# A change to a kernel

A Trainium2 kernel in raw Bass. Each change is traced through the code before it is run; then its result is given, and at the end why.

## The inputs

From the reference program:

~~~python
kernel_name = 'mk_seq_preln_d1_jaxref_r8_e2c8a8'
~~~

The reference program's inputs, by name, type and shape:

~~~text
L0_attn_x: float32 [8, 256, 128]
L0_attn_Wqkv: float32 [3072, 128]
L0_attn_bqkv: float32 [3072]
L0_attn_Wout: float32 [128, 1024]
L0_attn_bout: float32 [128]
L0_attn_rel_k_emb: float32 [129, 64]
L0_attn_rel_v_emb: float32 [129, 64]
L0_attn_alphas_raw: float32 [3, 16]
L0_ffn_base_w: float32 [128, 128]
L0_ffn_base_b: float32 [128]
L0_ffn_lora_A: float32 [128, 8]
L0_ffn_lora_B: float32 [8, 8, 128]
L0_ffn_router_w: float32 [8, 128]
L0_ffn_router_b: float32 [8]
~~~

## The kernel

This version passes the check below. Parts that the changes do not touch are left out, as marked.

~~~python
import numpy as np
import concourse.bass as bass
from concourse import mybir
from contextlib import ExitStack
def preln_attention_ffn(nc: bass.Bass, x_d, wqkv_d, bqkv_d, wout_d, bout_d, relk_d, relv_d, relvc_d, alphas_d,
                        wffn_d, bffn_d, lorab_d, out_d):
    f32, bf16 = mybir.dt.float32, mybir.dt.bfloat16
    ALU, ACT = mybir.AluOpType, mybir.ActivationFunctionType
    AX = mybir.AxisListType
    B, N, DIM = x_d.shape
    P = 128
    VOCAB, DH = relv_d.shape
    MAXREL = (VOCAB - 1) // 2
    NP = wqkv_d.shape[1] // (3 * P)
    ORDER = alphas_d.shape[1] // NP
# ... lines 16 to 18 left out
    E_ = 8
    R_ = lorab_d.shape[0] // E_
    SCALING = 16 / R_
    EPS = 1e-5
    T = N // P
    TILES = B * T
    PAIRS = B * NP
    HEADS = 2 * PAIRS
# ... lines 27 to 29 left out
    WIN = 192
    FILL = MAXREL - 1
    DYN = P + FILL
    ROW = 2 * DYN + P
    LEFT = MAXREL
    AROW = 2 * WIN + 2 * MAXREL
    FFN = DIM + E_ + R_
    DRING = 4
    band_d = [nc.dram_tensor(f"band_scratch{i}", (P, 2 * ROW), f32).ap() for i in range(2)]
    diag_d = [nc.dram_tensor(f"diag_scratch{i}", (P, AROW), f32).ap() for i in range(DRING)]
    ctx = ExitStack()
    with ctx:
        def sb(name, shape, dt=f32):
            return ctx.enter_context(nc.sbuf_tensor(name, shape, dt))
        def sem(name):
            return ctx.enter_context(nc.semaphore(name))
        ident = sb("ident", [P, P])
        ones = sb("ones", [P, P])
        mask = sb("mask", [P, 2, T, MAXREL])
# ... lines 49 to 51 left out
        relv = sb("relv", [P, T, DH])
        edge = sb("edge", [P, T, DH])
        clipv = sb("clipv", [P, DH])
# ... lines 55 to 62 left out
        bout = sb("bout", [P, DIM])
        wffn = sb("wffn", [P, FFN])
        bffn = sb("bffn", [P, FFN])
# ... lines 66 to 68 left out
        mv = sb("mv", [P, TILES, 2])
        std = sb("std", [P, TILES])
        rstd = sb("rstd", [P, TILES])
# ... lines 72 to 75 left out
        v_sb = [sb(f"v_sb{i}", [P, T, P]) for i in range(2)]
# ... lines 77 to 86 left out
        a_sb = [sb(f"a_sb{i}", [P, T, N]) for i in range(3)]
        aT = [sb(f"aT{i}", [P, 2, T, N]) for i in range(4)]
        clip = [sb(f"clip{i}", [P, 2, T, MAXREL]) for i in range(2)]
        diag = [sb(f"diag{i}", [P, 2, T, P]) for i in range(2)]
        diagT = [sb(f"diagT{i}", [P, 2, T, P]) for i in range(2)]
        r1T = [sb(f"r1T{i}", [P, N]) for i in range(3)]
        r2T = [sb(f"r2T{i}", [P, N]) for i in range(2)]
        r3T = [sb(f"r3T{i}", [P, N]) for i in range(2)]
        rows = [sb(f"rows{i}", [P, 2, T, P]) for i in range(2)]
# ... lines 96 to 101 stand in the diff
        ginv = sb("ginv", [P, TILES])
        gbf = sb("gbf", [P, TILES, E_], bf16)
        z_sb = sb("z_sb", [P, TILES, E_, R_])
        zT = sb("zT", [P, B, P])
        def pb(name):
            return ctx.enter_context(nc.psum_tensor(name, [P, 512], f32))
        ps_qk, ps_p0, ps_p1, ps_s0, ps_s1, ps_a, ps_d, ps_y = (
# ... lines 109 to 118 stand in the diff
        made, scratch_zero = sem("made"), sem("scratch_zero")
        relk_done, cols_done, relv_done = sem("relk_done"), sem("cols_done"), sem("relv_done")
        alpha_exp, alpha_done, wk_done = sem("alpha_exp"), sem("alpha_done"), sem("wk_done")
        dve_p, row_stats, var_done, std_done = sem("dve_p"), sem("row_stats"), sem("var_done"), sem("std_done")
        xn_done, xnT_ready, xnT_saved = sem("xn_done"), sem("xnT_ready"), sem("xnT_saved")
        qk_ready, qk_saved, q0_ready = sem("qk_ready"), sem("qk_saved"), sem("q0_ready")
        p_ready, band_saved, band_filled = sem("p_ready"), sem("band_saved"), sem("band_filled")
        band_out = [sem(f"band_out{i}") for i in range(4)]
        skew_in = [sem(f"skew_in{i}") for i in range(4)]
        s_ready, s_saved, s_added = sem("s_ready"), sem("s_saved"), sem("s_added")
        top_step, nmax_done = sem("top_step"), sem("nmax_done")
        limit_done, ramp_done, pen_added = sem("limit_done"), sem("ramp_done"), sem("pen_added")
        exp_done, rinv_done, normed = sem("exp_done"), sem("rinv_done"), sem("normed")
        diag_out = [sem(f"diag_out{i}") for i in range(DRING)]
        diag_in = [sem(f"diag_in{i}") for i in range(DRING)]
        t_ready, t_saved = sem("t_ready"), sem("t_saved")
        g_ready, g_saved, clipped = sem("g_ready"), sem("g_saved"), sem("clipped")
        v_ready, v_saved = sem("v_ready"), sem("v_saved")
# ... lines 137 to 145 stand in the diff
        by_done, warmed = sem("by_done"), sem("warmed")
        out_sent = sem("out_sent")
        block = ctx.enter_context(nc.Block())
        def on(p):
            return 0 <= p < PAIRS
        def past(p):
            return min(p + 1, PAIRS)
        def reach(eng, semaphore, value):
            if value > 0:
                eng.wait_ge(semaphore, value)
        def ring(eng, semaphores, i):
# ... lines 157 to 163 stand in the diff
        def _(sp):
            for g in range(GROUPS):
                sp.dma_start(x_sb[:, 4 * g:4 * g + 4, :], x_d[2 * g:2 * g + 2].rearrange("b (t p) d -> p (b t) d", p=P)
# ... lines 167 to 169 left out
            sp.dma_start(wqkv[:, 2:NP, :], wqkv_d[:, 2 * 3 * P:].rearrange("p (h c) -> p h c", h=NP - 2)).then_inc(w_in2, 16)
            sp.wait_ge(made, MADE)
# ... lines 172 to 239 left out
        def _(pool):
            nc.gpsimd.memset(ones[:], 1.0).then_inc(made, 1)
            nc.gpsimd.memset(zeros[:], 0.0).then_inc(made, 1)
            pool.wait_ge(made, 2)
            nc.gpsimd.affine_select(out=ident[:], in_=ones[:], compare_op=ALU.is_equal, fill=0.0, base=0,
                                    pattern=[[-1, P]], channel_multiplier=1).then_inc(made, 1)
            for h in range(2):
                nc.gpsimd.affine_select(out=mask[:, h, 0, :], in_=ones[:, 0:MAXREL], compare_op=ALU.is_ge, fill=0.0,
                                        base=-1, pattern=[[1, MAXREL]], channel_multiplier=-1).then_inc(made, 1)
                nc.gpsimd.affine_select(out=mask[:, h, 1, :], in_=ones[:, 0:MAXREL], compare_op=ALU.is_ge, fill=0.0,
                                        base=-1 - MAXREL, pattern=[[-1, MAXREL]], channel_multiplier=1).then_inc(made, 1)
            pool.wait_ge(made, 7)
# ... lines 252 to 257 stand in the diff
                pool.wait_ge(s_saved, g + 1)
                near = bass.AP(s_sb[g % 4][:].tensor, 0, [[T * N, P], [N + MAXREL, T], [1, WIN]])
                nc.gpsimd.tensor_tensor(near, near, skew[p % 2][:, g % 2, :, :], ALU.add).then_inc(s_added, 1)
            def negative_max(g):
                pool.wait_ge(top_step, 14 * g + 2)
                reach(pool, exp_done, T * (g - 1))
                nc.gpsimd.tensor_scalar(nmax[g % 2][:], top8[g % 2][:, :, 0], -1.0, 1.0, ALU.mult,
                                        ALU.mult).then_inc(nmax_done, 1)
            def scale_limit(g):
                pool.wait_ge(top_step, 14 * (g + 1))
                reach(pool, ramp_done, T * (g - 1))
                nc.gpsimd.tensor_scalar(limit[g % 2][:], top8[g % 2][:, :, TOPK - 1], STEEP, 1.0, ALU.mult,
                                        ALU.mult).then_inc(limit_done, 1)
# ... lines 271 to 275 left out
            def add_penalty(g):
                pool.wait_ge(ramp_done, T * (g + 1))
                nc.gpsimd.tensor_tensor(s_sb[g % 4][:], s_sb[g % 4][:], pen[g % 2][:], ALU.subtract).then_inc(pen_added, 1)
            def normalise(g):
                pool.wait_ge(rinv_done, g + 1)
                for t in range(T):
                    nc.gpsimd.tensor_scalar(a_sb[g % 3][:, t, :], a_sb[g % 3][:, t, :], rinv[g % 2][:, t:t + 1], 1.0,
                                            ALU.mult, ALU.mult).then_inc(normed, 1)
            def clip_block(p):
                pool.wait_ge(t_saved, 2 * p + 2)
                reach(pool, r1_ready, 2 * (p - 1))
                src = bass.AP(aT[p % 4][:].tensor, MAXREL, [[2 * T * N, P], [T * N, 2], [N + MAXREL, T], [1, MAXREL]])
                nc.gpsimd.tensor_tensor(clip[p % 2][:], src, mask[:], ALU.mult).then_inc(clipped, 1)
            def scale_wout(hp, a, e):
                pool.wait_ge(alpha_done, 1)
                pool.wait_ge(wout_in, 16 * 2)
# ... lines 292 to 297 stand in the diff
                if on(q - 2):
                    clip_block(q - 2)
                if on(q):
# ... lines 301 to 308 left out
                    normalise(2 * q - 1)
                if on(q):
                    scale_limit(2 * q)
# ... lines 312 to 317 stand in the diff
                    add_skew(2 * q + 2)
                if 1 <= q <= NP:
# ... lines 320 to 331 stand in the diff
            scale_limit(2 * q - 1)
            clip_block(q - 2)
            negative_max(2 * q)
            add_penalty(2 * q - 1)
            add_skew(2 * q + 1)
# ... lines 337 to 348 stand in the diff
                                        (bqkv[:], bqkv_d.rearrange("p (h c) -> p h c", h=NP), cols_in)):
                act.dma_start(dst, src).then_inc(semaphore, 16)
            act.wait_ge(var_done, 1)
            nc.scalar.activation(std[:, 0:4], mv[:, 0:4, 1], ACT.Sqrt).then_inc(std_done, 1)
            def save_xnT(g):
                act.wait_ge(xnT_ready, g + 1)
                nc.scalar.copy(xnT[:, g * 4 * P:(g + 1) * 4 * P], ps_y[:]).then_inc(xnT_saved, 1)
            def save_aT(g):
# ... lines 357 to 359 left out
                nc.scalar.copy(aT[p % 4][:, g % 2, :, :].rearrange("p c n -> p (c n)"), ps_a[:]).then_inc(t_saved, 1)
# ... lines 361 to 375 left out
            def save_queries(p):
                hp = p % NP
# ... lines 378 to 389 left out
            def save_band(p):
                for h in range(2):
                    ring(act, band_out, 2 * p + h - 4)
                    act.wait_ge(p_ready, 2 * p + h + 1)
                    nc.scalar.copy(band[p % 2][:, h, FILL:FILL + 2 * P], ps_p[h][:, 0:2 * P]).then_inc(band_saved, 1)
            def save_scores(p):
                for h in range(2):
                    act.wait_ge(s_ready, 2 * p + h + 1)
                    reach(act, exp_done, T * (2 * p + h - 3))
                    nc.scalar.copy(s_sb[(2 * p + h) % 4][:].rearrange("p t n -> p (t n)"), ps_s[h][:]).then_inc(s_saved, 1)
            def save_diagonals(p):
                act.wait_ge(g_ready, p + 1)
                reach(act, r1_ready, 2 * (p - 1))
                nc.scalar.copy(diagT[p % 2][:].rearrange("p h t n -> p (h t n)"), ps_d[:]).then_inc(g_saved, 1)
            def save_values(p):
# ... lines 405 to 416 stand in the diff
                reach(act, proj_done, p - 1)
                nc.scalar.copy(r2T[p % 2][:], ps_r2[:, 0:N]).then_inc(r2_saved, 1)
            def save_third(p):
                act.wait_ge(r3_ready, 2 * p + 2)
                reach(act, proj_done, p - 1)
                nc.scalar.copy(r3T[p % 2][:], ps_r3[:, 0:N]).then_inc(r3_saved, 1)
            def save_rows(q):
                i = q - 2
                a, e = (0 if on(q - 2) else 1), (2 if on(q - 3) else 1)
                act.wait_ge(rows_ready, i + 1)
                reach(act, r2_ready, 2 * (i - 1))
# ... lines 428 to 433 stand in the diff
                if on(q + 3):
                    save_queries(q + 3)
# ... lines 436 to 440 left out
                if on(q - 2):
                    save_diagonals(q - 2)
# ... lines 443 to 446 left out
                if on(q - 3):
                    save_second(q - 3)
# ... lines 449 to 455 stand in the diff
                    save_aT(2 * q - 1)
# ... lines 457 to 467 stand in the diff
            def save_zT(i, a, e):
                act.wait_ge(zT_ready, i + 1)
# ... lines 470 to 475 left out
            nc.scalar.activation(std[:, 4:TILES], mv[:, 4:TILES, 1], ACT.Sqrt).then_inc(std_done, 1)
# ... lines 477 to 483 left out
            act.wait_ge(relv_done, 2 * T + 1)
            for q in range(0, PAIRS):
# ... lines 486 to 526 stand in the diff
        def _(dve):
            steps = [0]
            def own(ins):
                steps[0] += 1
                ins.then_inc(dve_p, 1)
                dve.wait_ge(dve_p, steps[0])
            def moments(a, e):
                for i in range(a, e):
                    if i % 4 == 0:
                        dve.wait_ge(x_in[i // 4], 16)
                    nc.vector.bn_stats(stats[:, i, :], x_sb[:, i, :]).then_inc(row_stats, 1)
                for i in range(a, e):
                    dve.wait_ge(row_stats, a + i + 1)
# ... lines 540 to 595 left out
            def row_moments(b):
                n = 2 * TILES + 2 * T * b
                dve.wait_ge(y_done, b + 1)
                for t in range(T):
                    nc.vector.bn_stats(stats[:, T * b + t, :], y_sb[:, T * b + t, :]).then_inc(row_stats, 1)
                for t in range(T):
                    dve.wait_ge(row_stats, n + t + 1)
                    nc.vector.bn_aggr(mv[:, T * b + t, :], stats[:, T * b + t, :]).then_inc(row_stats, 1)
            def mask_last(g):
                dve.wait_ge(top_step, STEPS * (g + 1))
                dve.wait_ge(pen_added, g - 1)
                for t in range(T):
                    own(nc.vector.tensor_scalar(pen[g % 2][:, t, :], s_sb[g % 4][:, t, :], top8[g % 2][:, t, TOPK - 1:TOPK],
                                                PENALTY, ALU.is_lt, ALU.mult))
                nc.vector.tensor_tensor(s_sb[g % 4][:], s_sb[g % 4][:], pen[g % 2][:], ALU.subtract).then_inc(pen_added, 1)
            def normalise_last(g):
                dve.wait_ge(rinv_done, g + 1)
# ... lines 613 to 644 stand in the diff
                    dve.wait_ge(l_ready, T * i + t + 1)
                    nc.vector.tensor_tensor(o_sb[:, T * a + t:T * e:T, :],
                                            ps_l[T * i + t][:, 0:(e - a) * DIM].rearrange("p (i d) -> p i d", d=DIM),
                                            y_sb[:, T * a + t:T * e:T, :], ALU.add).then_inc(o_done, 1)
            for g in range(HEADS):
                top(g)
                if g == 0:
                    dve.wait_ge(alpha_exp, 1)
# ... lines 653 to 685 stand in the diff
            mm, transpose = nc.tensor.matmul, nc.tensor.transpose
            def normal_columns(g):
                pe.wait_ge(xn_done, 4 * (g + 1))
                reach(pe, xnT_saved, g)
                for i in range(4):
                    last = transpose(ps_y[:, i * P:(i + 1) * P], xn[:, 4 * g + i, :], ident[:])
                last.then_inc(xnT_ready, 1)
            def attention_columns(g):
                pe.wait_ge(normed, T * (g + 1))
                reach(pe, t_saved, g)
                for c in range(T):
                    for t in range(T):
                        last = transpose(ps_a[:, c * N + t * P:c * N + (t + 1) * P],
                                         a_sb[g % 3][:, t, c * P:(c + 1) * P], ident[:])
                last.then_inc(t_ready, 1)
            def queries_and_keys(p):
                b, hp = divmod(p, NP)
# ... lines 703 to 715 left out
            def values(p):
                b, hp = divmod(p, NP)
                pe.wait_ge(qk_saved, 2 * past(p + 4))
                reach(pe, v_saved, p)
                for c in range(T):
                    last = mm(ps_v[:, c * P:(c + 1) * P], xnT[:, b * N + c * P:b * N + (c + 1) * P],
                              wqkv[:, hp, 2 * P:3 * P], start=True, stop=True)
                last.then_inc(v_ready, 1)
            def relative_keys(p):
# ... lines 725 to 729 left out
                for t in range(T):
                    for h in range(2):
                        d = slice(h * DH, (h + 1) * DH)
                        last = mm(ps_p[h][:, t * P:(t + 1) * P], q_sb[p % 3][d, t * P:(t + 1) * P], relkt[d, t, :],
                                  start=True, stop=True)
                        if t == T - 1:
                            last.then_inc(p_ready, 1)
            def scores(p):
                pe.wait_ge(qk_saved, 2 * p + 2)
                reach(pe, s_saved, 2 * p)
                for t in range(T):
                    for h in range(2):
                        d = slice(h * DH, (h + 1) * DH)
                        last = mm(ps_s[h][:, t * N:(t + 1) * N], q_sb[p % 3][d, t * P:(t + 1) * P], k_sb[p % 3][d, :],
                                  start=True, stop=True)
                        if t == T - 1:
                            last.then_inc(s_ready, 1)
# ... lines 747 to 774 stand in the diff
                        d = slice(h * DH, (h + 1) * DH)
# ... lines 776 to 804 stand in the diff
            def powers_back(q):
                pe.wait_ge(r1_saved, 2 * past(q - 2))
                reach(pe, r2_saved, q - 2)
                for i, r in ((0, r1T[(q - 2) % 3]), (1, r2T[(q - 3) % 2])):
                    if on(q - 2 - i):
                        for t in range(T):
# ... lines 811 to 817 stand in the diff
                    relative_keys(q + 2)
                if on(q + 1):
# ... lines 820 to 822 left out
                if on(q - 2):
                    diagonal_columns(q - 2)
                if on(q - 3):
                    second_power(q - 3)
                if on(q - 4):
                    third_power(q - 4)
                if on(q - 2):
                    first_power(q - 2)
                if on(q - 1):
                    attention_columns(2 * q - 1)
                    values(q - 1)
                if on(q - 4):
# ... lines 835 to 855 stand in the diff
                last.then_inc(zT_ready, 1)
            def experts(i, a, e):
                pe.wait_ge(zT_saved, i + 1)
                for b in range(a, e):
                    for t in range(T):
                        z = slice(t * E_ * R_, (t + 1) * E_ * R_)
                        last = mm(ps_l[T * i + t][:, (b - a) * DIM:(b - a + 1) * DIM], zT[z, b, :], lorab[z, :],
                                  start=True, stop=True)
                        if b == e - 1:
                            last.then_inc(l_ready, 1)
            pe.wait_ge(made, MADE)
# ... lines 867 to 874 left out
            for q in range(0, PAIRS):
                slot(q)
# ... lines 877 to 921 stand in the diff
           L0_attn_rel_v_emb, L0_attn_alphas_raw, L0_ffn_base_w, L0_ffn_base_b, L0_ffn_lora_A, L0_ffn_lora_B,
           L0_ffn_router_w, L0_ffn_router_b):
    import concourse.bacc as bacc
    from concourse.bass_utils import run_bass_kernel_spmd
    f = {k: np.asarray(v) for k, v in dict(
        x=L0_attn_x, wqkv=L0_attn_Wqkv, bqkv=L0_attn_bqkv, wout=L0_attn_Wout, bout=L0_attn_bout,
        relk=L0_attn_rel_k_emb, relv=L0_attn_rel_v_emb, alphas=L0_attn_alphas_raw, bw=L0_ffn_base_w,
# ... lines 929 to 932 left out
    relv = f["relv"][::-1]
# ... lines 934 to 957 left out
~~~

## The check

Each version is built for the chip and then run in the instruction-level simulator with its race detector on. The run must end, and the outputs must be finite and agree with the reference within bounds. A version can fail by a data race, a semaphore race, a deadlock, NaN or inf, wrong values, a read of memory that it has not written, or a refusal by the build. The simulator fills memory that was never written with NaN and refuses most reads of bytes that still belong to an earlier tile.

## Change 1, to the kernel above

~~~diff
--- before.py
+++ after.py
@@ -96,6 +96,9 @@
         y_sb, yn, ynT, o_sb = x_sb, xn, xnT, xn
         ffn = sb("ffn", [P, TILES, FFN])
         warm = sb("warm", [P, 1])
+        halves = sb("halves", [P, T])
+        eps = sb("eps", [P, 1])
+        shift = sb("shift", [P, TILES])
         lmax = sb("lmax", [P, TILES])
         gate = sb("gate", [P, TILES, E_])
         gsum = sb("gsum", [P, TILES])
@@ -109,10 +112,8 @@
             pb(n) for n in ("ps_qk", "ps_p0", "ps_p1", "ps_s0", "ps_s1", "ps_a", "ps_d", "ps_y"))
         ps_p, ps_s = [ps_p0, ps_p1], [ps_s0, ps_s1]
         ps_v, ps_r1, ps_r2, ps_r3, ps_rows = ps_qk, ps_d, ps_p1, ps_p0, ps_d
-        ps_x = [ps_s0, ps_s1, ps_s0, ps_s1, ps_y]
-        ps_f = [ps_s0, ps_s1, ps_s0, ps_s1, ps_s0, ps_s1, ps_s0, ps_p0]
         ps_z = [ps_qk, ps_a, ps_d]
-        ps_l = [ps_s0, ps_s1, ps_qk, ps_a, ps_p0, ps_p1]
+        ps_l = [ps_s0, ps_s1, ps_qk, ps_a, ps_y, ps_p1]
         x_in = [sem(f"x_in{g}") for g in range(TILES // 4)]
         relk_in, cols_in, w_in, w_in2, late_in, wout_in, ffn_in = (
             sem(n) for n in ("relk_in", "cols_in", "w_in", "w_in2", "late_in", "wout_in", "ffn_in"))
@@ -137,9 +138,12 @@
         r1_ready, r2_ready, r3_ready = sem("r1_ready"), sem("r2_ready"), sem("r3_ready")
         r1_saved, r2_saved, r3_saved = sem("r1_saved"), sem("r2_saved"), sem("r3_saved")
         rows_ready, rows_saved = sem("rows_ready"), sem("rows_saved")
-        proj_done, y_done, y_stats = sem("proj_done"), sem("y_done"), sem("y_stats")
-        std2_done, yn_done, ynT_ready, ynT_saved = sem("std2_done"), sem("yn_done"), sem("ynT_ready"), sem("ynT_saved")
-        f_ready, f_saved = sem("f_ready"), sem("f_saved")
+        proj_done, y_done, var2_done = sem("proj_done"), sem("y_done"), sem("var2_done")
+        rstd2_done, shift_done, yn_done = sem("rstd2_done"), sem("shift_done"), sem("yn_done")
+        ynT_ready, ynT_saved, layer_ready, layer_saved = (
+            sem(n) for n in ("ynT_ready", "ynT_saved", "layer_ready", "layer_saved"))
+        last_root, last_yn, last_ynT, last_f = sem("last_root"), sem("last_yn"), sem("last_ynT"), sem("last_f")
+        f_ready, f_saved, last_f_saved = sem("f_ready"), sem("f_saved"), sem("last_f_saved")
         lmax_done, gate_exp = sem("lmax_done"), sem("gate_exp")
         z_done, zT_ready, zT_saved = sem("z_done"), sem("zT_ready"), sem("zT_saved")
         l_ready, o_done = sem("l_ready"), sem("o_done")
@@ -157,7 +161,8 @@
             if i >= 0:
                 eng.wait_ge(semaphores[i % len(semaphores)], 16 * (i // len(semaphores) + 1))
         SLOTS = range(-3, PAIRS + 4)
-        MADE = 1 + 1 + 1 + 4 + 1 + 1 + 1
+        MADE = 1 + 1 + 1 + 4 + 1 + 1 + 1 + 1 + 1
+        INSIDE = B - 2
         DONE = TILES - T
         GROUPS = TILES // 4
         @block.sync
@@ -252,6 +257,8 @@
             nc.gpsimd.tensor_scalar(mask[:, :, 1, :], mask[:, :, 1, :], -1.0, 1.0, ALU.mult, ALU.mult).then_inc(made, 1)
             nc.gpsimd.memset(bffn[:, DIM + E_:FFN], 0.0).then_inc(made, 1)
             nc.gpsimd.memset(warm[:], 1.0).then_inc(made, 1)
+            nc.gpsimd.memset(halves[:], -0.5).then_inc(made, 1)
+            nc.gpsimd.memset(eps[:], EPS).then_inc(made, 1)
             def add_skew(g):
                 p = g // 2
                 ring(pool, skew_in, g)
@@ -292,6 +299,31 @@
                 for i in range(a, e):
                     nc.gpsimd.tensor_scalar(wk[:, i, hp, :], wout[:, hp, :], al[:, hp, i:i + 1], 1.0, ALU.mult,
                                             ALU.mult).then_inc(wk_done, 1)
+            def second_variance(b):
+                i = slice(T * b, T * (b + 1))
+                pool.wait_ge(row_stats, 2 * TILES + 2 * T * (b + 1))
+                nc.gpsimd.tensor_scalar(rstd[:, i], mv[:, i, 1], EPS, 1.0, ALU.add, ALU.mult).then_inc(var2_done, 1)
+                nc.gpsimd.tensor_scalar(shift[:, i], mv[:, i, 0], -1.0, 1.0, ALU.mult, ALU.mult).then_inc(var2_done, 1)
+            def second_scale(b):
+                i = slice(T * b, T * (b + 1))
+                pool.wait_ge(var2_done, 2 * (b + 1))
+                nc.gpsimd.tensor_tensor(rstd[:, i], rstd[:, i], halves[:], ALU.pow).then_inc(rstd2_done, 1)
+            def second_normal(b):
+                i = slice(T * b, T * (b + 1))
+                pool.wait_ge(rstd2_done, b + 1)
+                nc.gpsimd.tensor_tensor(shift[:, i], shift[:, i], rstd[:, i], ALU.mult).then_inc(shift_done, 1)
+                pool.wait_ge(shift_done, b + 1)
+                for i in range(T * b, T * (b + 1)):
+                    nc.gpsimd.tensor_scalar(yn[:, i, :], y_sb[:, i, :], rstd[:, i:i + 1], shift[:, i:i + 1], ALU.mult,
+                                            ALU.add).then_inc(yn_done, 1)
+            def second_steps(q):
+                b = q // NP - 1
+                if b >= 0 and q % NP == 5:
+                    second_variance(b)
+                if b >= 0 and q % NP == 6:
+                    second_scale(b)
+                if b >= 0 and q % NP == 7:
+                    second_normal(b)
             def slot(q):
                 if on(q - 1):
                     scale_limit(2 * q - 1)
@@ -312,6 +344,7 @@
                     negative_max(2 * q + 1)
                 if 1 <= q <= NP:
                     scale_wout(q - 1, 0, 2)
+                second_steps(q)
                 if on(q):
                     add_penalty(2 * q)
                 if on(q + 1):
@@ -320,12 +353,9 @@
                     scale_wout(q - 1, 2, ORDER)
                 if on(q):
                     normalise(2 * q)
-            def add_base(i, a, e):
-                pool.wait_ge(f_saved, e // T)
-                if i == 2:
-                    pool.wait_ge(z_done, 1)
-                pool.wait_ge(y_done, e // T)
+            def add_base(a, e):
                 nc.gpsimd.tensor_tensor(y_sb[:, a:e, :], y_sb[:, a:e, :], ffn[:, a:e, 0:DIM], ALU.add).then_inc(by_done, 1)
+            pool.wait_ge(made, MADE)
             for q in range(-3, PAIRS - 1):
                 slot(q)
             q = PAIRS - 1
@@ -337,12 +367,17 @@
             normalise(2 * q - 1)
             scale_limit(2 * q)
             negative_max(2 * q + 1)
+            second_steps(q)
             add_penalty(2 * q)
             normalise(2 * q)
             clip_block(q - 1)
             clip_block(q)
-            for i, (a, e) in enumerate(((0, 4), (4, 8), (8, DONE), (DONE, TILES))):
-                add_base(i, a, e)
+            pool.wait_ge(normed, T * HEADS)
+            for i, (a, e) in enumerate(((0, T * INSIDE // 2), (T * INSIDE // 2, T * INSIDE), (T * INSIDE, DONE))):
+                pool.wait_ge(f_saved, i + 1)
+                add_base(a, e)
+            pool.wait_ge(last_f_saved, 1)
+            add_base(DONE, TILES)
         @block.scalar
         def _(act):
             for dst, src, semaphore in ((relk[0:DH, :], relk_d, relk_in), (relk[DH:P, :], relk_d, relk_in),
@@ -405,12 +440,12 @@
                 act.wait_ge(v_ready, p + 1)
                 reach(act, r1_ready, 2 * (p - 1))
                 nc.scalar.copy(v_sb[p % 2][:].rearrange("p t d -> p (t d)"), ps_v[:, 0:N]).then_inc(v_saved, 1)
-            def save_first(p):
+            def save_first(p, r1):
                 hp = p % NP
                 act.wait_ge(r1_ready, 2 * p + 2)
                 reach(act, proj_done, p - 2)
                 for t in range(T):
-                    nc.scalar.activation(r1T[p % 3][:, t * P:(t + 1) * P], ps_r1[:, t * P:(t + 1) * P], ACT.Identity,
+                    nc.scalar.activation(r1T[p % 3][:, t * P:(t + 1) * P], r1[:, t * P:(t + 1) * P], ACT.Identity,
                                          bias=rcol[:, hp, t:t + 1], scale=1.0).then_inc(r1_saved, 1)
             def save_second(p):
                 act.wait_ge(r2_ready, 2 * p + 2)
@@ -428,6 +463,22 @@
                 reach(act, r3_ready, 2 * (i - 2))
                 nc.scalar.copy(rows[i % 2][:, a:e, :, :].rearrange("p r t d -> p (r t d)"),
                                ps_rows[:, a * N:e * N]).then_inc(rows_saved, 1)
+            def save_rows_of(r, i, count):
+                act.wait_ge(rows_ready, count)
+                nc.scalar.copy(rows[i][:, r, :, :].rearrange("p t d -> p (t d)"), ps_rows[:, r * N:(r + 1) * N]
+                               ).then_inc(rows_saved, 1)
+            def save_ynT(b):
+                act.wait_ge(ynT_ready, b + 1)
+                nc.scalar.copy(ynT[:, T * b * P:T * (b + 1) * P], ps_p0[:, N:2 * N]).then_inc(ynT_saved, 1)
+            def save_layer(b, t):
+                act.wait_ge(layer_ready, T * b + t + 1)
+                nc.scalar.copy(ffn[:, T * b + t, :], ps_p1[:, N:N + FFN]).then_inc(layer_saved, 1)
+            def second_steps(q):
+                b = q // NP - 2
+                if 0 <= b < INSIDE and q % NP == 0:
+                    save_ynT(b)
+                if 0 <= b < INSIDE and q % NP in (1, 2):
+                    save_layer(b, q % NP - 1)
             def slot(q):
                 if on(q - 1):
                     ramp(2 * q - 1)
@@ -449,7 +500,8 @@
                 if on(q - 4):
                     save_third(q - 4)
                 if on(q - 2):
-                    save_first(q - 2)
+                    save_first(q - 2, ps_r1)
+                second_steps(q)
                 if on(q):
                     exponent(2 * q)
                 if on(q - 1):
@@ -457,11 +509,6 @@
                     save_values(q - 1)
                 if on(q - 2):
                     save_rows(q)
-            def root(a, e):
-                nc.scalar.activation(std[:, a:e], mv[:, a:e, 1], ACT.Sqrt).then_inc(std2_done, 1)
-            def save_ynT(g, a, e):
-                act.wait_ge(ynT_ready, g + 1)
-                nc.scalar.copy(ynT[:, a * P:e * P], ps_x[g][:, 0:(e - a) * P]).then_inc(ynT_saved, 1)
             def gate_weights(i, a, e):
                 act.wait_ge(lmax_done, i + 1)
                 nc.scalar.activation(gate[:, a:e, :], gate[:, a:e, :], ACT.Exp).then_inc(gate_exp, 1)
@@ -486,41 +533,40 @@
                 slot(q)
                 if 0 <= q < GROUPS - 1:
                     save_xnT(q + 1)
-                if q == PAIRS - 2:
-                    act.wait_ge(y_stats, 1)
-                    root(0, DONE)
+            save_values(PAIRS - 1)
+            save_ynT(INSIDE)
             q = PAIRS
+            save_diagonals(q - 2)
             save_aT(2 * q - 2)
             exponent(2 * q - 1)
-            save_diagonals(q - 2)
             save_second(q - 3)
             save_third(q - 4)
-            save_values(q - 1)
+            save_first(q - 2, ps_r1)
+            save_rows(q)
             save_aT(2 * q - 1)
-            save_first(q - 2)
-            save_ynT(0, 0, 4)
-            save_ynT(1, 4, 8)
-            save_rows(q)
-            save_diagonals(q - 1)
             save_second(q - 2)
-            save_first(q - 1)
-            save_ynT(2, 8, 12)
-            save_ynT(3, 12, DONE)
-            save_third(q - 3)
-            save_rows(q + 1)
-            save_second(q - 1)
-            save_third(q - 2)
-            save_rows(q + 2)
-            save_third(q - 1)
             gate_weights(0, 0, DONE)
             nc.scalar.activation(warm[:, 0:1], warm[:, 0:1], ACT.Sqrt).then_inc(warmed, 1)
+            save_third(q - 3)
+            act.wait_ge(r3_ready, 2 * (q - 3))
+            save_rows_of(1, (q - 1) % 2, q)
+            save_third(q - 2)
+            save_diagonals(q - 1)
+            save_first(q - 1, ps_s1)
+            act.wait_ge(r2_ready, 2 * (q - 2))
+            save_rows_of(0, (q - 1) % 2, q + 1)
             save_zT(0, 0, 4)
+            save_second(q - 1)
+            act.wait_ge(r3_ready, 2 * (q - 2))
+            save_rows_of(1, q % 2, q + 2)
             save_zT(1, 4, B - 1)
-            act.wait_ge(y_stats, 2)
-            root(DONE, TILES)
+            save_third(q - 1)
+            act.wait_ge(row_stats, 4 * TILES)
+            nc.scalar.activation(std[:, DONE:TILES], mv[:, DONE:TILES, 1], ACT.Sqrt, bias=eps[:, 0:1]).then_inc(last_root, 1)
             act.wait_ge(warmed, 1)
             nc.scalar.activation(warm[:, 0:1], warm[:, 0:1], ACT.Exp).then_inc(warmed, 1)
-            save_ynT(4, DONE, TILES)
+            act.wait_ge(last_f, T)
+            nc.scalar.copy(ffn[:, DONE:TILES, :].rearrange("p t c -> p (t c)"), ps_p0[:, 0:T * FFN]).then_inc(last_f_saved, 1)
             gate_weights(1, DONE, TILES)
             save_zT(2, B - 1, B)
         @block.vector
@@ -613,32 +659,28 @@
                 for t in range(T):
                     nc.vector.tensor_scalar(a_sb[g % 3][:, t, :], a_sb[g % 3][:, t, :], rinv[g % 2][:, t:t + 1], None,
                                             ALU.mult).then_inc(normed, 1)
-            def second_normal(a, e):
-                for i in range(a, e):
-                    nc.vector.tensor_scalar(yn[:, i, :], y_sb[:, i, :], mv[:, i, 0:1], rstd[:, i:i + 1],
-                                            ALU.subtract, ALU.mult).then_inc(yn_done, 1)
-            def ready_variance(a, e):
-                dve.wait_ge(row_stats, 2 * TILES + 2 * e)
-                nc.vector.tensor_scalar(mv[:, a:e, 1], mv[:, a:e, 1], EPS, None, ALU.add).then_inc(y_stats, 1)
-            def add_layer_bias(b):
-                dve.wait_ge(f_ready, b + 1)
-                nc.vector.tensor_tensor(ffn[:, T * b:T * (b + 1), :],
-                                        ps_f[b][:, 0:T * FFN].rearrange("p (t c) -> p t c", t=T),
+            def add_bias(a, e):
+                dve.wait_ge(layer_saved, e)
+                nc.vector.tensor_tensor(ffn[:, a:e, 0:DIM + E_], ffn[:, a:e, 0:DIM + E_],
+                                        bffn[:, 0:DIM + E_].unsqueeze(1).to_broadcast([P, e - a, DIM + E_]), ALU.add
+                                        ).then_inc(f_saved, 1)
+            def add_layer_bias(a, e):
+                dve.wait_ge(f_ready, 1)
+                nc.vector.tensor_tensor(ffn[:, a:e, :], ps_s0[:, 0:T * FFN].rearrange("p (t c) -> p t c", t=T),
                                         bffn[:].unsqueeze(1).to_broadcast([P, T, FFN]), ALU.add).then_inc(f_saved, 1)
-            def low_rank(i, a, e):
+            def gate_logits(a, e, logits):
+                own(nc.vector.tensor_reduce(lmax[:, a:e], logits, AX.X, ALU.max))
+                nc.vector.tensor_tensor(gate[:, a:e, :], logits, lmax[:, a:e].unsqueeze(2).to_broadcast([P, e - a, E_]),
+                                        ALU.subtract).then_inc(lmax_done, 1)
+            def low_rank(i, a, e, middle):
                 n = e - a
-                dve.wait_ge(f_saved, e // T)
-                own(nc.vector.tensor_reduce(lmax[:, a:e], ffn[:, a:e, DIM:DIM + E_], AX.X, ALU.max))
-                nc.vector.tensor_tensor(gate[:, a:e, :], ffn[:, a:e, DIM:DIM + E_],
-                                        lmax[:, a:e].unsqueeze(2).to_broadcast([P, n, E_]), ALU.subtract).then_inc(lmax_done, 1)
                 dve.wait_ge(gate_exp, i + 1)
                 own(nc.vector.tensor_reduce(gsum[:, a:e], gate[:, a:e, :], AX.X, ALU.add))
                 own(nc.vector.reciprocal(ginv[:, a:e], gsum[:, a:e]))
                 own(nc.vector.tensor_tensor(gbf[:, a:e, :], gate[:, a:e, :],
                                             ginv[:, a:e].unsqueeze(2).to_broadcast([P, n, E_]), ALU.mult))
                 nc.vector.tensor_tensor(z_sb[:, a:e, :, :], gbf[:, a:e, :].unsqueeze(3).to_broadcast([P, n, E_, R_]),
-                                        ffn[:, a:e, DIM + E_:FFN].unsqueeze(2).to_broadcast([P, n, E_, R_]),
-                                        ALU.mult).then_inc(z_done, 1)
+                                        middle.unsqueeze(2).to_broadcast([P, n, E_, R_]), ALU.mult).then_inc(z_done, 1)
             def send_rows(i, a, e):
                 dve.wait_ge(by_done, (2, 3, 4)[i])
                 for t in range(T):
@@ -653,33 +695,34 @@
                     own(nc.vector.tensor_scalar(al[:], al[:], 1.0, None, ALU.add))
                     nc.vector.reciprocal(al[:], al[:]).then_inc(alpha_done, 1)
                 q = g // 2
-                if g == 2 * (PAIRS - 3):
-                    ready_variance(0, DONE)
                 if g % 2 == 0 and q >= NP + 4 and q % NP == 4:
                     add_projection(q // NP - 1)
                     row_moments(q // NP - 1)
             mask_last(HEADS - 1)
-            dve.wait_ge(std2_done, 1)
-            own(nc.vector.reciprocal(rstd[:, 0:DONE], std[:, 0:DONE]))
-            second_normal(0, 4)
+            dve.wait_ge(ffn_in, 64)
+            add_bias(0, T * INSIDE // 2)
             divide(HEADS - 1)
             normalise_last(HEADS - 1)
-            second_normal(4, DONE)
-            dve.wait_ge(ffn_in, 64)
-            for b in range(B - 1):
-                add_layer_bias(b)
-            low_rank(0, 0, DONE)
+            add_bias(T * INSIDE // 2, T * INSIDE)
+            add_layer_bias(T * INSIDE, DONE)
+            dve.wait_ge(f_saved, 3)
+            gate_logits(0, DONE, ffn[:, 0:DONE, DIM:DIM + E_])
+            low_rank(0, 0, DONE, ffn[:, 0:DONE, DIM + E_:FFN])
             add_projection(B - 1)
             row_moments(B - 1)
-            dve.wait_ge(row_stats, 4 * TILES)
-            nc.vector.tensor_scalar(mv[:, DONE:TILES, 1], mv[:, DONE:TILES, 1], EPS, None, ALU.add).then_inc(y_stats, 1)
+            dve.wait_ge(last_root, 1)
+            own(nc.vector.reciprocal(rstd[:, DONE:TILES], std[:, DONE:TILES]))
+            for i in range(DONE, TILES):
+                nc.vector.tensor_scalar(yn[:, i, :], y_sb[:, i, :], mv[:, i, 0:1], rstd[:, i:i + 1],
+                                        ALU.subtract, ALU.mult).then_inc(last_yn, 1)
+            dve.wait_ge(ynT_ready, B)
+            nc.vector.tensor_copy(ynT[:, DONE * P:TILES * P], ps_y[:, 0:T * P]).then_inc(last_ynT, 1)
             send_rows(0, 0, 4)
-            dve.wait_ge(std2_done, 2)
-            own(nc.vector.reciprocal(rstd[:, DONE:TILES], std[:, DONE:TILES]))
-            second_normal(DONE, TILES)
+            dve.wait_ge(last_f, T)
+            last = ps_p0[:, 0:T * FFN].rearrange("p (t c) -> p t c", t=T)
+            gate_logits(DONE, TILES, last[:, :, DIM:DIM + E_])
             send_rows(1, 4, B - 1)
-            add_layer_bias(B - 1)
-            low_rank(1, DONE, TILES)
+            low_rank(1, DONE, TILES, last[:, :, DIM + E_:FFN])
             send_rows(2, B - 1, B)
         @block.tensor
         def _(pe):
@@ -747,28 +790,33 @@
             def diagonal_columns(p):
                 for g in (2 * p, 2 * p + 1):
                     ring(pe, diag_in, g)
-                reach(pe, rows_saved, p)
+                reach(pe, rows_saved, p if p < PAIRS - 1 else p + 1)
                 for h in range(2):
                     for t in range(T):
                         last = transpose(ps_d[:, (h * T + t) * P:(h * T + t + 1) * P], diag[p % 2][:, h, t, :], ident[:])
                 last.then_inc(g_ready, 1)
-            def first_power(p):
+            def value_part(p, r1):
                 pe.wait_ge(v_saved, p + 1)
                 pe.wait_ge(t_saved, 2 * p + 2)
-                pe.wait_ge(g_saved, p + 1)
-                pe.wait_ge(clipped, p + 1)
                 for c in range(T):
                     for h in range(2):
                         d = slice(h * DH, (h + 1) * DH)
-                        mm(ps_r1[d, 0:N], v_sb[p % 2][:, c, d], aT[p % 4][:, h, c, :], start=(c == 0), stop=False)
+                        mm(r1[d, 0:N], v_sb[p % 2][:, c, d], aT[p % 4][:, h, c, :], start=(c == 0), stop=False)
+            def relative_part(p, r1):
+                pe.wait_ge(g_saved, p + 1)
+                pe.wait_ge(clipped, p + 1)
                 for t in range(T):
                     for h in range(2):
                         d = slice(h * DH, (h + 1) * DH)
-                        mm(ps_r1[d, t * P:(t + 1) * P], relv[:, t, :], diagT[p % 2][:, h, t, :], start=False, stop=False)
+                        mm(r1[d, t * P:(t + 1) * P], relv[:, t, :], diagT[p % 2][:, h, t, :], start=False, stop=False)
                 for h in range(2):
                     d = slice(h * DH, (h + 1) * DH)
-                    mm(ps_r1[d, MAXREL:MAXREL + P], clipv[:], clip[p % 2][:, h, :, :].rearrange("p t n -> p (t n)"),
+                    mm(r1[d, MAXREL:MAXREL + P], clipv[:], clip[p % 2][:, h, :, :].rearrange("p t n -> p (t n)"),
                        start=False, stop=True).then_inc(r1_ready, 1)
+            def first_power(p):
+                pe.wait_ge(g_saved, p + 1)
+                value_part(p, ps_r1)
+                relative_part(p, ps_r1)
             def next_power(ps, r, i, p, ready):
                 for c in range(T):
                     for h in range(2):
@@ -776,29 +824,33 @@
                         last = mm(ps[d, 0:N], r[:, i, c, d], aT[p % 4][:, h, c, :], start=(c == 0), stop=(c == T - 1))
                         if c == T - 1:
                             last.then_inc(ready, 1)
-            def project(p):
+            def project(p, parts=range(ORDER)):
                 b, hp = divmod(p, NP)
                 pe.wait_ge(wk_done, ORDER * min(p + 1, NP))
-                pe.wait_ge(r1_saved, 2 * p + 2)
-                pe.wait_ge(r2_saved, p + 1)
-                if hp == 0:
-                    reach(pe, y_done, b)
-                    for t in range(T):
-                        mm(ps_y[:, t * DIM:(t + 1) * DIM], ident[:], bout[:], start=(t == 0), stop=False)
-                for i, r in enumerate((r1T[p % 3], r2T[p % 2], r3T[p % 2])):
-                    if i == 2:
+                for i in parts:
+                    r = (r1T[p % 3], r2T[p % 2], r3T[p % 2])[i]
+                    if i == 0:
+                        pe.wait_ge(r1_saved, 2 * p + 2)
+                        if hp == 0:
+                            reach(pe, y_done, b)
+                            for t in range(T):
+                                mm(ps_y[:, t * DIM:(t + 1) * DIM], ident[:], bout[:], start=(t == 0), stop=False)
+                    elif i == 1:
+                        pe.wait_ge(r2_saved, p + 1)
+                    else:
                         pe.wait_ge(r3_saved, p + 1)
                     for t in range(T):
                         last = mm(ps_y[:, t * DIM:(t + 1) * DIM], r[:, t * P:(t + 1) * P], wk[:, i, hp, :],
                                   start=False, stop=(hp == NP - 1 and i == ORDER - 1 and t == T - 1))
-                last.then_inc(proj_done, 1)
+                    if i == ORDER - 1:
+                        last.then_inc(proj_done, 1)
             def second_power(p):
-                pe.wait_ge(rows_saved, p + 1)
+                pe.wait_ge(rows_saved, p + 1 if p < PAIRS - 1 else p + 2)
                 pe.wait_ge(band_saved, 2 * past(p + 5))
                 reach(pe, r2_saved, p)
                 next_power(ps_r2, rows[p % 2], 0, p, r2_ready)
             def third_power(p):
-                pe.wait_ge(rows_saved, p + 2)
+                pe.wait_ge(rows_saved, p + 2 if p < PAIRS - 1 else p + 3)
                 pe.wait_ge(band_saved, 2 * past(p + 6))
                 reach(pe, r3_saved, p)
                 next_power(ps_r3, rows[(p + 1) % 2], 1, p, r3_ready)
@@ -811,7 +863,30 @@
                             last = transpose(ps_rows[:, (i * T + t) * P:(i * T + t + 1) * P], r[:, t * P:(t + 1) * P],
                                              ident[:])
                 last.then_inc(rows_ready, 1)
+            def power_back(r, source):
+                for t in range(T):
+                    last = transpose(ps_rows[:, (r * T + t) * P:(r * T + t + 1) * P], source[:, t * P:(t + 1) * P], ident[:])
+                last.then_inc(rows_ready, 1)
+            def second_columns(b):
+                pe.wait_ge(yn_done, T * (b + 1))
+                reach(pe, ynT_saved, b)
+                for t in range(T):
+                    last = transpose(ps_p0[:, N + t * P:N + (t + 1) * P], yn[:, T * b + t, :], ident[:])
+                last.then_inc(ynT_ready, 1)
+            def layer(b, t):
+                pe.wait_ge(ffn_in, 64)
+                pe.wait_ge(ynT_saved, b + 1)
+                reach(pe, layer_saved, T * b + t)
+                i = T * b + t
+                mm(ps_p1[:, N:N + FFN], ynT[:, i * P:(i + 1) * P], wffn[:], start=True, stop=True).then_inc(layer_ready, 1)
+            def second_steps(q):
+                b = q // NP - 2
+                if 0 <= b < INSIDE and q % NP == 0:
+                    second_columns(b)
+                if 0 <= b < INSIDE and q % NP in (1, 2):
+                    layer(b, q % NP - 1)
             def slot(q):
+                second_steps(q)
                 if on(q + 3):
                     queries_and_keys(q + 3)
                 if on(q + 2):
@@ -835,21 +910,9 @@
                     project(q - 4)
                 if on(q - 2):
                     powers_back(q)
-            def second_columns(g, a, e):
-                pe.wait_ge(yn_done, e)
-                reach(pe, ynT_saved, g - 1)
-                for i in range(a, e):
-                    last = transpose(ps_x[g][:, (i - a) * P:(i - a + 1) * P], yn[:, i, :], ident[:])
-                last.then_inc(ynT_ready, 1)
-            def layer(b):
-                pe.wait_ge(ynT_saved, 4 if b < B - 1 else 5)
-                reach(pe, f_saved, b - 1)
-                for t in range(T):
-                    i = b * T + t
-                    last = mm(ps_f[b][:, t * FFN:(t + 1) * FFN], ynT[:, i * P:(i + 1) * P], wffn[:], start=True, stop=True)
-                last.then_inc(f_ready, 1)
             def middle_columns(i, a, e):
                 pe.wait_ge(z_done, 1 if e < B else 2)
+                pe.wait_ge((v_saved, t_saved, rows_saved)[i], (PAIRS, HEADS, PAIRS + 2)[i])
                 for b in range(a, e):
                     last = transpose(ps_z[i][:, (b - a) * P:(b - a + 1) * P],
                                      z_sb[:, T * b:T * (b + 1), :, :].rearrange("p t e r -> p (t e r)"), ident[:])
@@ -877,45 +940,60 @@
                 if 0 <= q < GROUPS - 1:
                     normal_columns(q + 1)
             q = PAIRS
-            pe.wait_ge(ffn_in, 64)
+            values(q - 1)
+            second_columns(INSIDE)
+            diagonal_columns(q - 2)
             attention_columns(2 * q - 2)
-            diagonal_columns(q - 2)
             second_power(q - 3)
+            pe.wait_ge(ynT_saved, INSIDE + 1)
+            for t in range(T):
+                i = T * INSIDE + t
+                last = mm(ps_s0[:, t * FFN:(t + 1) * FFN], ynT[:, i * P:(i + 1) * P], wffn[:], start=True, stop=True)
+            last.then_inc(f_ready, 1)
             third_power(q - 4)
-            values(q - 1)
+            first_power(q - 2)
+            project(q - 4)
+            powers_back(q)
             attention_columns(2 * q - 1)
-            first_power(q - 2)
-            second_columns(0, 0, 4)
-            second_columns(1, 4, 8)
-            powers_back(q)
-            project(q - 4)
+            second_power(q - 2)
+            third_power(q - 3)
+            pe.wait_ge(s_saved, HEADS)
+            value_part(q - 1, ps_s1)
+            pe.wait_ge(rows_saved, q - 1)
+            pe.wait_ge(r2_saved, q - 1)
+            power_back(1, r2T[(q - 2) % 2])
+            project(q - 3)
+            third_power(q - 2)
             diagonal_columns(q - 1)
-            second_power(q - 2)
-            first_power(q - 1)
-            second_columns(2, 8, 12)
-            second_columns(3, 12, DONE)
-            third_power(q - 3)
-            layer(0)
-            powers_back(q + 1)
-            project(q - 3)
-            layer(1)
+            project(q - 2, (0, 1))
+            relative_part(q - 1, ps_s1)
+            project(q - 2, (2,))
+            pe.wait_ge(r1_saved, 2 * q)
+            power_back(0, r1T[(q - 1) % 3])
+            middle_columns(0, 0, 4)
             second_power(q - 1)
-            third_power(q - 2)
-            layer(2)
-            powers_back(q + 2)
-            layer(3)
-            layer(4)
+            middle_columns(1, 4, B - 1)
+            pe.wait_ge(r2_saved, q)
+            power_back(1, r2T[(q - 1) % 2])
+            project(q - 1, (0,))
             third_power(q - 1)
-            layer(5)
-            layer(6)
-            project(q - 2)
-            project(q - 1)
-            middle_columns(0, 0, 4)
-            middle_columns(1, 4, B - 1)
+            project(q - 1, (1, 2))
+            pe.wait_ge(f_saved, 3)
             experts(0, 0, 4)
             experts(1, 4, B - 1)
-            second_columns(4, DONE, TILES)
-            layer(B - 1)
+            pe.wait_ge(r3_saved, q)
+            for t in range(T):
+                mm(ps_p0[:, t * FFN:(t + 1) * FFN], ident[:], bffn[:], start=(t == 0), stop=False)
+            pe.wait_ge(last_yn, T)
+            pe.wait_ge(y_done, B)
+            for t in range(T):
+                last = transpose(ps_y[:, t * P:(t + 1) * P], yn[:, DONE + t, :], ident[:])
+            last.then_inc(ynT_ready, 1)
+            pe.wait_ge(last_ynT, 1)
+            for t in range(T):
+                i = DONE + t
+                mm(ps_p0[:, t * FFN:(t + 1) * FFN], ynT[:, i * P:(i + 1) * P], wffn[:], start=False,
+                   stop=(t == T - 1)).then_inc(last_f, 1)
             middle_columns(2, B - 1, B)
             experts(2, B - 1, B)
 def kernel(L0_attn_x, L0_attn_Wqkv, L0_attn_bqkv, L0_attn_Wout, L0_attn_bout, L0_attn_rel_k_emb,
~~~

### Trace

1. The diff, hunk by hunk.
- New SBUF tensors `halves`, `eps`, `shift`. `ps_x` and `ps_f` are removed, and `ps_l[4]` becomes `ps_y`.
- New semaphores `var2_done`, `rstd2_done`, `shift_done`, `layer_*`, `last_*`. `MADE` becomes 12 and `INSIDE = B - 2`.
- Pool: two memsets, a second layer norm (with `ALU.pow`) in the slots, `wait_ge(made, MADE)`, and a new `add_base` tail.
- ACT: `save_ynT` from `ps_p0[:, N:2N]`, `save_layer` from `ps_p1[:, N:N+FFN]`, `save_rows_of`, a new tail.
- DVE: `add_bias`, `gate_logits`, and a last batch read from `ps_p0`.
- PE: `first_power` and `project` are split, `second_steps` opens each slot, and the tail is new.

2. Numbers. The old `ps_f` had 8 entries, so B = 8. A bank of 512 = T·N gives T = 2, N = 256, TILES = 16, DONE = 14, INSIDE = 6. `2T*b` per `row_moments` ends at 4·TILES = 64. DIM = 128. `zT` slices give T·E_·R_ = 128, so R_ = 8 and FFN = 144. N+FFN = 400 ≤ 512. The tests `q % NP == 7` need NP ≥ 8; NP = 8 gives PAIRS = 64, HEADS = 128.

3. `made`. Pool posts 2+1+4+1+1+1+2 = 12, equal to `MADE`. `halves` and `eps` are covered for Pool by the new wait. ACT reads `eps` only after `row_stats` 64, which follows Pool work issued behind that wait.

4. Pool's second norm. For batch b it runs at q = 8(b+1)+5, +6, +7. `row_moments(b)` runs at q = 8(b+1)+4 and ends at 32+4(b+1), the value waited for. For b = 6 the steps fall on q = 61, 62, 63, and the hand-written q = 63 calls `second_steps`. `yn_done` reaches 14 = T(INSIDE+1). `var2_done`, `rstd2_done` and `shift_done` each guard the next read. The `xn` alias behind `yn` was consumed by `normal_columns` long before. On `ALU.pow` on Pool, the Trainium skill does not say, so the question stays open.

5. `ps_p0` upper half. Can `second_columns(b)` at q = 16, 24, …, 56 write while ACT still reads the bank? The Trainium skill, "PSUM — Partial Sum Buffer", states that two engines on one bank and quadrant collide even on disjoint columns. ACT's readers in slot q-1 are `save_band(q+1)` and `save_third(q-5)`. PE's `project(q-5)` in slot q-1 waits on `r3_saved ≥ q-4`. `third_power(q-5)` waited on `band_saved ≥ 2·past(q+1)`. Both reads are finished.

6. The read side of that bank. ACT's `save_ynT(b)` stands after `save_first(q - 2, ps_r1)` in ACT's slot q. `save_first` waits for `r1_ready ≥ 2(q-2)+2`, which comes from PE's `first_power(q-2)` late in PE's slot q. Before that, PE writes `ps_p0` twice, in `relative_keys(q+2)` and `third_power(q-4)`, at columns 0:256. Those matmuls are complete before the copy starts, and their `start=True` clears bits, not data, so columns 256:512 survive. The next PE write to the bank is in slot q+1, which opens with `layer(b, 0)` waiting on `ynT_saved ≥ b+1`. That wait closes `ps_p0`.

7. `ps_p1`, t = 0. `layer(b,0)` writes at the start of slot q = 17. The earlier reads `save_second(q-4)` and `save_band` come before `save_ynT` on ACT, and PE waited on `r2_saved ≥ q-3` in `powers_back(q-1)`. `save_layer(b,0)` again follows `save_first(q-2)`. Slot 18 opens with `layer(b,1)` and `reach(pe, layer_saved, T*b+1)`, so this read is done before the bank is written.

8. `ps_p1`, t = 1. `save_layer(b,1)` runs in ACT's slot q = 18 after `save_first(16)`. The next PE write to `ps_p1` is `relative_keys(21)` in slot 19, and slot 19 has no `second_steps`. Does PE wait for anything ACT does after `save_layer`? `values(q-1)` waits on `v_saved ≥ q-1`, which is ACT's slot q-1. `attention_columns(2q-1)` waits on `t_saved ≥ 2q-1`, that is `save_aT(2q-2)`, whose place in the slot is left out; only `save_aT(2q-1)` is printed after `second_steps`. `powers_back(18)` waits on `r1_saved ≥ 2·17`, the instruction just before `save_layer`. So PE leaves slot 18 at the moment ACT starts the copy.

9. Slot 19 on PE. `queries_and_keys(22)` comes first and writes `ps_qk`, which aliases `ps_v`. ACT reads `ps_v` in `save_values(17)` at the end of its slot 18, after `save_layer`. The passing order therefore needs a `v_saved` wait there, but lines 703 to 715 and 725 to 729 are left out. If the wait exists, it orders PE after a later ACT instruction, with `layer_saved` itself never waited on until slot 25. The deciding line is not printed.

10. Tail, `ps_p0`. PE runs `values(63)`, `second_columns(6)`, `diagonal_columns(62)`, `attention_columns(126)`, `second_power(61)`, then waits for `ynT_saved ≥ 7` before `third_power(60)`. `save_third(59)` was waited on in `project(59)`. ACT's `save_values(63)` needs `v_ready` 64, which is PE's first tail step, and that step needs only `v_saved ≥ 63`. No cycle arises.

11. Tail, `ps_s0`. The layer matmul writes it. `save_scores(63)` ran in ACT's slot 62, and `attention_columns(126)` waited on `normed` for g = 126, which depends on `s_saved` 127. `experts(0)` waits on `f_saved ≥ 3` before it rewrites `ps_s0`. `ps_s1` is guarded by `s_saved ≥ HEADS`, and by `r1_saved ≥ 128` before `experts`.

12. Tail, `ps_d`. `rows_ready` reaches 63 at `powers_back(64)`, then 64, 65, 66 from the three `power_back` calls, matching counts q, q+1, q+2. The first `power_back` waits on `rows_saved ≥ 63`. `diagonal_columns(63)` waits for 64. The second `power_back` follows `g_saved` 64, the third follows `second_power(63)` with `rows_saved ≥ 65`, and `middle_columns(2)` waits for 66. `third_power(62)` needs 64 and reads `rows[1][1]`; `third_power(63)` needs 66 and reads `rows[0][1]`. Both match the saves.

13. `ps_y`, `ps_qk`, `ps_a`. `experts(1)` writes `ps_qk` and `ps_a` after `zT_saved ≥ 2`. The last transposes wait on `y_done ≥ 8`. `experts(2)` rewrites `ps_y` after `last_ynT`. `proj_done` still increments once per pair.

14. Last `ps_p0`. ACT copies it after `last_f ≥ 2`. DVE's `gate_logits(DONE, …)` reads the same bank after the same `last_f ≥ 2`. Nothing orders the ACT copy against the DVE `tensor_reduce` and `tensor_tensor`. The PSUM page cited in step 5 counts a ScalarE read against a VectorE read on one bank and quadrant as a collision. `low_rank(1)` is safe behind `gate_exp` 2. `gate_logits` is unordered on every schedule.

15. `y_sb` and `ffn`. The removed `y_done` waits are covered by Pool's own norm for batches 0 to 6 and through `last_f_saved` for the last; no operand of `add_base` needs `z_done`. `add_base` reads columns 0:DIM after `add_bias`.

16. Weighing. The counts close and no cycle was found. The refusal of `pow` is unsupported by any line. Step 9 rests on unseen lines. Step 14 shows two engines reading one bank with no order. It counts only if the detector treats read against read as a bank conflict, which is uncertain. Without that, the version would pass. The forecast is a bank conflict on `ps_p0`.

Verdict before the run: it fails with a data race (chance of passing: 42 in 100).

### Result

The version failed with a data race.

~~~text
PsumBankConflict: PSUM bank conflict (core 0): Activation READ(ps_p0) and the earlier DVE READ(ps_p0) both use PSUM bank 1, partitions 0-31, and nothing orders them: the earlier instruction is DVE instruction #2043 and engine Activation is only synchronized with DVE instructions through #2040.
Prior Instruction I-12228 : DVE TensorReduce wait:S[last_f]>=2 out=[dt.float32@lmax_set+14:[[16, 128], [1, 2]]] in=[dt.float32@ps_p0_set+128:[[512, 128], [144, 2], [1, 8]]] op=AluOpType.max axis=AxisListType.X  update:S[dve_p]++1
Current Instruction I-7923 : ACT TensorCopy wait:S[last_f]>=2 out=[dt.float32@ffn_set+2016:[[2304, 128], [1, 288]]] in=[dt.float32@ps_p0_set:[[512, 128], [1, 288]]]  update:S[last_f_saved]++1
~~~

## Trying a fix

Step 14 found this fault: DVE instruction #2043, the TensorReduce on `ps_p0`, and ACT's copy into `ffn` both start at `last_f>=2`, while ACT is synchronized only through DVE #2040. The copy needs a wait on `lmax_done`, posted after both `gate_logits` reads.

~~~diff
--- before.py
+++ after.py
@@ -567,4 +567,5 @@
             nc.scalar.activation(warm[:, 0:1], warm[:, 0:1], ACT.Exp).then_inc(warmed, 1)
             act.wait_ge(last_f, T)
+            act.wait_ge(lmax_done, 2)
             nc.scalar.copy(ffn[:, DONE:TILES, :].rearrange("p t c -> p (t c)"), ps_p0[:, 0:T * FFN]).then_inc(last_f_saved, 1)
             gate_weights(1, DONE, TILES)
~~~

The second `lmax_done` comes from the last DVE read in `gate_logits(DONE, TILES, ...)`, so the copy follows both reads. The remaining DVE read waits for `gate_exp` 2, which ACT posts after the copy. Between `last_f` and `lmax_done` 2 DVE needs nothing from this copy, so no cycle arises. `add_base(DONE, TILES)` still waits on `last_f_saved`. The main risk is a wrong value or a hidden fault in the last output steps. Chance of passing: 88 in 100.

The patched version passed the check.

The run confirms that ordering ACT's copy behind both `gate_logits` reads clears the conflict, and the check found no second fault behind it; the patched version was not run on a chip. The patch cures the fault. The copy can no longer overlap those reads, which the shared bank forbids anyway, and it can no longer run before them. `dve.wait_ge(last_f_saved, 1)` before `gate_logits(DONE, ...)` was another place to mend (not run).

## Why change 1 failed

The rule is in the Trainium skill, "PSUM — Partial Sum Buffer": two engines on one bank and quadrant collide, reads against reads included. A chip would be harmed if the two reads overlap: status 1004 and mostly wrong data for the readers (not run). Before the change, DVE alone read the bank in `add_layer_bias`, and the gate steps read `ffn` in SBUF.

The trace in hindsight. Step 14 decided it, and it holds. Step 10 is loose: `values(63)` needs not only `v_saved ≥ 63` but also `qk_saved ≥ 128`, from `2 * past(p + 4)`; `values(62)` had already waited for that value, so its conclusion of no cycle stands.

The result settles two doubts. Step 16 called it "uncertain" whether read against read counts as a bank conflict; the detector reports it as one. Step 4's `ALU.pow` on Pool was not refused, since the failing version built and ran into its tail, and the patched version passed with it.

Steps 8 and 9 rested on left-out lines for a possible `ps_p1` race between `save_layer` and `relative_keys`. The patched version does not touch those lines and passed in the simulator.

To carry over. When a change lets two engines use the same PSUM bank and quadrant, whether they read or write, check that a wait orders the two uses. A semaphore value that releases both of them does not. Either one waits for the other, or they use different banks or quadrants.
